# A change to a kernel

A Trainium2 kernel in raw Bass. Each change is traced through the code before it is run; then its result is given, and at the end why.

## The inputs

From the reference program:

~~~python
kernel_name = 'mk_rec_standalone_d1_rec_r8_705aee'
_drawn_inputs = setup_inputs
def setup_inputs(seed: int=0):
    np.random.seed(seed)
    _w = jnp.asarray
    def _rec_inputs():
        import jax
        import jax.numpy as jnp
        _rk = jax.random.key(seed)
        r_input = jax.random.randint(jax.random.fold_in(_rk, 1), (512, 200), 23, 149997, jnp.int32)
        return r_input
    r_input = _rec_inputs()
    def _L0_rec_setup():
        import jax, jax.numpy as jnp
        import numpy as np
        NTOKEN = 18750
        NINP = 64
        NHID = 2 * NINP
        NEDGE = 300000
        B, L = (64, 200)
        def gcn_conv(x, W, b, src, dst, n):
            h = x @ W
            deg = jnp.zeros((n,), h.dtype).at[dst].add(1.0) + 1.0
            dinv = jax.lax.rsqrt(deg)
            norm = dinv[src] * dinv[dst]
            agg = jax.ops.segment_sum(h[src] * norm[:, None], dst, num_segments=n)
            return agg + h * (dinv * dinv)[:, None] + b
        key = jax.random.key(seed)
        ks = jax.random.split(key, 8)
        def xavier(k, shape):
            scale = (2.0 / (shape[0] + shape[1])) ** 0.5
            return scale * jax.random.normal(k, shape, jnp.float32)
        emb = xavier(ks[0], (NTOKEN, NINP)).at[0].set(0.0)
        W1 = xavier(ks[1], (NINP, NHID))
        b1 = jnp.zeros((NHID,), jnp.float32)
        W2 = xavier(ks[2], (NHID, NINP))
        b2 = jnp.zeros((NINP,), jnp.float32)
        edge_index = jax.random.randint(ks[3], (2, NEDGE), 0, NTOKEN, dtype=jnp.int32).astype(jnp.int64)
        inp = jax.random.randint(ks[4], (B, L), 0, NTOKEN, dtype=jnp.int32).astype(jnp.int64)
        input_timestamp = jax.random.randint(ks[5], (B, L), 0, 37500, dtype=jnp.int32).astype(jnp.int64)
        return {'emb': emb, 'W1': W1, 'b1': b1, 'W2': W2, 'b2': b2, 'input': inp, 'input_timestamp': input_timestamp, 'edge_index': edge_index}
    _L0_rec_all = _L0_rec_setup()
    _L0_rec_in = {k: v for k, v in _L0_rec_all.items() if k in ('emb', 'W1', 'b1', 'W2', 'b2', 'input_timestamp', 'edge_index')}
    del _L0_rec_all
    return {'r_input': r_input, 'L0_rec_emb': _L0_rec_in['emb'], 'L0_rec_W1': _L0_rec_in['W1'], 'L0_rec_b1': _L0_rec_in['b1'], 'L0_rec_W2': _L0_rec_in['W2'], 'L0_rec_b2': _L0_rec_in['b2'], 'L0_rec_input_timestamp': _L0_rec_in['input_timestamp'], 'L0_rec_edge_index': _L0_rec_in['edge_index']}
def setup_inputs(seed=0):
    import zlib
    import numpy as np
    out = dict(_drawn_inputs(seed))
    spreads = {'L0_rec_b1': (0.0, 0.1), 'L0_rec_b2': (0.0, 0.1)}
    factors = {'L0_rec_emb': 8.0, 'L0_rec_W1': 8.0}
    for name, (base, spread) in spreads.items():
        noise = np.random.default_rng([zlib.crc32(name.encode()), seed]).standard_normal(out[name].shape)
        drawn = base * np.exp(spread * noise) if base else spread * noise
        out[name] = jnp.asarray(drawn.astype(out[name].dtype))
    for name, factor in factors.items():
        out[name] = (out[name] * factor).astype(out[name].dtype)
    return out
~~~

## The kernel

This version passes the check below. Parts that the changes do not touch are left out, as marked.

~~~python
# ... lines 1 to 4 stand in the diff
ALU = mybir.AluOpType
ACT = mybir.ActivationFunctionType
AX = mybir.AxisListType
F32 = mybir.dt.float32
BF16 = mybir.dt.bfloat16
I32 = mybir.dt.int32
I16 = mybir.dt.int16
P = 128
NODES, F, HID, EDGES = 18750, 64, 128, 300000
BATCH, SEQ = 512, 200
# ... lines 15 to 24 stand in the diff
NBATCH = 19
PADB = BB * NBATCH
# ... lines 27 to 29 left out
ROW = PARTS * F
ARENA = 260 * ROW
CHUNKS, SB = 5, 16
COLS = (1 << SB) // P
ALL = CHUNKS * COLS
# ... lines 35 to 46 left out
SUP, SPE, WIN = 3, 39, 3
CELLS = BLOCKS // WIN
ST = SPE * CELLS
ZB0 = SPE * SUP
ZB = BLOCKS - ZB0
ZT, ZLAST = 18, 10
DT = (ZB - 1) * ZT + ZLAST
OV, THIRD = 48, 17
OT = 3 * SPE
ZOFF = (SPE + 1) * 512 - ZB0 * P
HIGH = SPE + 1
BT = 4
NB = -(-ST // BT)
NPAIR = -(-NB // 2)
GT = -(-ST // P)
DZ, DO = GT * P, GT * P + ZT * ZB
RING = 18
# ... lines 64 to 95 stand in the diff
    line = nc.dram_tensor("line", (ALL, P), F32, kind="Internal").ap()
# ... lines 97 to 102 stand in the diff
            return ctx.enter_context(nc.sbuf_tensor(name, shape, dt))
        def sem(name):
            return ctx.enter_context(nc.semaphore(name))
# ... lines 106 to 108 left out
        acc = arena[:, PADB * ROW:PADB * ROW + 2 * PADB * F].bitcast(F32)
# ... lines 110 to 130 left out
        keys = sb("keys", [P, 2 * ALL], F32)
# ... lines 132 to 137 left out
        src_of, beyond, o_list = k_e[:, 0:P].bitcast(I32), k_e[:, P:2 * P], k_e[:, 2 * P:3 * P]
# ... lines 139 to 141 left out
        io_r = sb("io_r", [P, RT], I32)
# ... lines 143 to 173 left out
        inside = sb("inside", [P, GT + 1], F32)
        begin = sb("begin", [P, GT + 1], I32)
        bad = sb("bad", [P, GT + 4], F32)
        bad_h = sb("bad_h", [P, 1], BF16)
        flag = sb("flag", [1, 1], I32)
# ... lines 179 to 190 left out
        rowf = sb("rowf", [P, 1], F32)
        ident = sb("ident", [P, P], F32)
# ... lines 193 to 202 left out
        b1r = sb("b1r", [HID, P], F32)
        b2r = sb("b2r", [P, F], F32)
# ... lines 205 to 221 stand in the diff
        lrow = sb("lrow", [P, F], F32)
# ... lines 223 to 230 left out
        psum = [ctx.enter_context(nc.psum_tensor(f"ps{i}", [P, 512], F32)) for i in range(8)]
        pg = psum[0:2]
        py = [psum[2:4], psum[4:6]]
# ... lines 234 to 290 left out
        d_ready = sem("d_ready")
        ymm = sem("ymm")
        y_evac = sem("y_evac")
        gathered = [sem(f"gathered{u}") for u in range(RING)]
# ... lines 295 to 306 left out
        x_chain = sem("x_chain")
        held = sem("held")
# ... lines 309 to 320 left out
        tab1_out = [sem(f"tab1_out{n}") for n in range(UR)]
        tab_in = [sem(f"tab_in{n}") for n in range(4)]
# ... lines 323 to 332 stand in the diff
        out_idx = sem("out_idx")
        round_done = sem("round_done")
        put = [sem(f"put{q}") for q in range(QG)]
        block = ctx.enter_context(nc.Block())
        OH_STEP = 2 * HU - HU // 3
# ... lines 338 to 393 left out
        final, spare = cur, other
# ... lines 395 to 404 left out
        LISTED, LIST_STEP, LATE_STEP = 150, 4, 25
        LATE = [sl for sl in range(SPE) if close_batch(sl) - 3 < LISTED]
        Z_ORDER = [list(range(ZB)), [ZB - 1] + list(range(ZB - 1))]
        Z_PLACE = [[places.index(blk) for blk in range(ZB)] for places in Z_ORDER]
        def planned(layer):
# ... lines 410 to 415 left out
            if layer == 0:
                for sl in LATE:
                    at = LISTED + 4 + LATE_STEP * LATE.index(sl)
                    late[at] = sl
                    due[at] = due.get(at, []) + [("m", sl, third) for third in range(3)]
            left = [("z", blk, n) for blk in Z_ORDER[layer] for n in range(ZT if blk < ZB - 1 else ZLAST)]
# ... lines 422 to 428 stand in the diff
                    if n == (ZT if blk < ZB - 1 else ZLAST) - 1:
# ... lines 430 to 434 left out
        PLAN, MINI = zip(*(planned(layer) for layer in range(2)))
        ITEMS = [[item for now in plan for item in now] for plan in PLAN]
        FIRST_ITEM = [[sum(len(now) for now in plan[:j]) for j in range(NB + 1)] for plan in PLAN]
        NI = len(ITEMS[0])
# ... lines 439 to 447 left out
        UNITS = [units_of(layer) for layer in range(2)]
        NU = len(UNITS[0])
# ... lines 450 to 459 left out
        def rows_out(upto, n):
            return 16 * (TAB1[n] + sum(len(stores(b, blocks)) for b, blocks, _ in UNITS[1][n:upto:UR]))
        def units_for(q):
            own = [u for u, (b, n, at) in enumerate(UNITS[1]) if min(rows for _, _, rows in stores(b, n)) < GROUPS[q] * SLOT]
            return max(own) + 1
        UPTO = [units_for(q) for q in range(EG)]
        STORED_AT = [UNITS[1][upto - 1][2] + 10 for upto in UPTO]
        FILL_FROM, FILL_STEP, FILLS = 18, 2, RT // FILL
        SCATTER_AT = 2 * (FILL_FROM + FILL_STEP * FILLS) + 16
        def units_at(layer, j):
            return [(u, b, n) for u, (b, n, at) in enumerate(UNITS[layer]) if at == j]
        def ring_used(layer, u):
            return layer * len(range(u, NI, RING))
# ... lines 473 to 481 left out
        PREPARED = prep_at(GT - 1) + 6
        LIST_AT = PREPARED + 3
# ... lines 484 to 490 left out
            def add(self):
                self.eng.reg_add(self.reg, self.reg, 1)
            def value(self):
                return self.eng.snap(self.reg, min_val=0, max_val=1 << 24)
        @block.sync
        def _(sp):
# ... lines 497 to 509 left out
            for g in range(NBATCH):
# ... lines 511 to 516 stand in the diff
                sp.wait_ge(rel_ready, g + 1)
# ... lines 518 to 590 left out
        def _(pool):
# ... lines 592 to 618 left out
            def cell_rows(g):
# ... lines 620 to 623 left out
                pool.indirect_dma_start(
                    out=cell_row[:, g % 2, :], out_offset=None, in_=flat,
                    in_offset=bass.IndirectOffsetOnAxis(ap=begin[:, g:g + 1], axis=0)).then_inc(cell_in[g % 2], 16)
# ... lines 627 to 631 left out
            pool.indirect_dma_start(
                out=z_rows[0:ZB, :], out_offset=None, in_=flat,
                in_offset=bass.IndirectOffsetOnAxis(ap=begin[0:ZB, GT:GT + 1], axis=0)).then_inc(z_in, 16)
            result = out.rearrange("a b f -> (a b) f")
            def early_gather(t):
                if t == 0:
                    pool.wait_ge(picked, 1)
                    pool.wait_ge(last_in, 16 * (len(EMPTY) + 1))
                if t % OG == 0:
                    for n in range(UR):
# ... lines 642 to 655 stand in the diff
            many = None
            for layer in range(2):
# ... lines 658 to 661 left out
                else:
                    for n in range(UR):
                        pool.wait_ge(tab1_out[n], 16 * TAB1[n])
                between = {}
                if layer == 0:
                    for g in range(1, GT):
                        for at, what in ((prep_at(g) - 2, rank_rows), (prep_at(g) + 1, cell_rows)):
                            if what is cell_rows or g > 1:
                                between.setdefault(FIRST_ITEM[0][max(at, 0)] + RING, []).append((what, g))
                else:
# ... lines 672 to 680 stand in the diff
                        what(*((g, g + 1) if what is rank_rows else (g,)))
                    if kind != "z" and not listed:
# ... lines 683 to 685 left out
                    pool.wait_ge(zmm, layer * NI + i + 1)
                    pool.indirect_dma_start(
                        out=zring[:, i % RING, :], out_offset=None, in_=rows_of,
# ... lines 689 to 694 stand in the diff
                with pool.If(many >= 1):
                    pool.wait_ge(x_begin, layer + 1)
                    pool.dma_start(k_a.rearrange("p (q e) -> p q e", e=P), line.rearrange("(q p) e -> p q e", p=P)).then_inc(x_keys, 16)
                    with pool.Fori(0, ALL) as t:
                        pool.wait_ge(x_idx, t + (layer * ALL + 1))
                        pool.sem_inc(held, 1)
                        pool.indirect_dma_start(
                            out=zring[:, 0, :], out_offset=None, in_=rows_of,
                            in_offset=bass.IndirectOffsetOnAxis(ap=xsrc[:, 0:1], axis=0)).then_inc(x_got[layer], 16)
                    pool.wait_ge(x_sums, layer + 1)
                    if layer == 0:
                        for n in range(UR):
                            pool.wait_ge(tab1_out[n], 16 * TAB1[n])
                        for lo, up in PIECES:
                            pool.dma_start(table1[lo * P:up * P, :].rearrange("(b p) f -> p b f", p=P),
# ... lines 710 to 770 stand in the diff
            act.activation(first_sign[:, :], nlo[:, 0:1], ACT.Sign)
            with act.Fori(0, HALVES // HU) as i:
# ... lines 773 to 831 left out
            for layer in range(2):
                for j in range(NB + LAG):
                    if j < NB:
                        act.wait_ge(ymm, layer * NB + j - 1 + FREE)
                        for h in range(2):
                            act.wait_ge(gmm, 2 * layer * NB + 2 * j + h + 1)
# ... lines 838 to 845 left out
                    if layer == 0:
                        for u, b, n in units_at(0, j - 3):
                            act.wait_ge(unit_x, u + 1)
                            if u >= UR:
                                act.wait_ge(tab1_out[u % UR], 16 * (u // UR))
                            act.activation(xpart[:, u % UR, 0:n, 0, :], acc3[:, b:b + n, :], ACT.Copy).then_inc(unit_hi, 1)
# ... lines 852 to 863 stand in the diff
            pe.sem_inc(hist_mm, HFREE)
            pe.sem_inc(ymm, FREE)
            pe.sem_inc(zmm, RING)
            pe.wait_ge(const, 2)
            pe.wait_ge(w_in, 64)
            pe.transpose(psum[6][:, 0:F], w1s[:, :], ident[0:F, 0:F]).then_inc(setup_mm, 1)
# ... lines 870 to 926 left out
            for n, (ready, src, units) in enumerate(turns):
                pe.wait_ge(k_stage, ready - 2)
# ... lines 929 to 932 left out
                for c in range(units):
                    if c * COLS == CUT:
                        pe.wait_ge(k_stage, ready)
                    for q in range(COLS // P):
# ... lines 937 to 945 stand in the diff
            for c in range(CHUNKS):
# ... lines 947 to 951 left out
            def turn_cells(g):
# ... lines 953 to 955 left out
                pe.transpose(pt[:, 0:P], cell_row[:, g % 2, 0:P], ident[:, :]).then_inc(cell_tr, 1)
# ... lines 957 to 1031 left out
                def scatter(j, t, k):
                    c = j * BT + t
                    if c >= ST:
                        return
                    sl, w = c // CELLS, c % CELLS
                    if w == 0 and k == 0:
                        own_rows(sl)
                    mm = pe.matmul(sums(sl, k), dwin[:, j % 2, t, k * P:(k + 1) * P], grow[:, j % 2, t * ROW:(t + 1) * ROW],
                                   start=False, stop=(w == CELLS - 1 and k >= 1))
                    if k == SUP - 1 and (t == BT - 1 or c == ST - 1):
                        mm.then_inc(ymm, 1)
# ... lines 1043 to 1097 left out
        def _(dve):
# ... lines 1099 to 1102 left out
            def note(ins):
                at[0] += 1
                ins.then_inc(step, 1)
            def link(ins):
                at[0] += 1
                ins.then_inc(step, 1)
                dve.wait_ge(step, at[0])
# ... lines 1110 to 1217 left out
            def requests(n):
# ... lines 1219 to 1225 left out
                elif n == 1:
# ... lines 1227 to 1235 left out
                    link(dve.tensor_scalar(t1, t2, 9, None, ALU.logical_shift_left))
                    link(dve.tensor_scalar(t2, req[:, :], P - 1, None, ALU.bitwise_and))
# ... lines 1238 to 1259 stand in the diff
                dve.tensor_tensor(b[:, :, 1, :], a[:, :, 0, :], a[:, :, 1, :], ALU.max).then_inc(k_stage, 1)
            n_turn, came = 0, None
            for what, k, src, dst, before, wide, cut in steps:
                if before:
                    dve.wait_ge(k_stage, before)
                if what == "sign":
                    a, b = (x.rearrange("p (g j) -> p g j", j=P) for x in (src, dst))
                    dve.tensor_tensor(b, a, sgn_t[:, k:k + 1, :].to_broadcast([P, ALL // P, P]), ALU.mult).then_inc(k_stage, 1)
# ... lines 1268 to 1283 left out
                else:
                    requests(n_turn)
                    n_turn += 1
                    def came(c0, c1, n=n_turn - 1, k=k, dst=dst, rows=what == "from_l"):
                        if rows:
                            for c in range(c0, c1):
                                dve.wait_ge(turned, TURNED[n] + c + 1)
                                to, sgn = dst[:, c * COLS:(c + 1) * COLS], sgn_l[:, k - 8, :]
# ... lines 1292 to 1294 left out
                                else:
                                    dve.tensor_tensor(to, psum[c][:, 0:COLS], sgn, ALU.mult).then_inc(ev_dve, 1)
                            dve.wait_ge(ev_dve, EV[n][0] + c1)
                        else:
                            dve.wait_ge(ev_act, EV[n][1] + c1)
# ... lines 1300 to 1306 stand in the diff
            link(dve.tensor_scalar(lead[:, 1, :], leads, 16, 255, ALU.logical_shift_right, ALU.bitwise_and))
            note(dve.tensor_scalar(lead_h[:, 0, :], lead[:, 0, :], 256.0, None, ALU.mult))
# ... lines 1309 to 1362 left out
            for h in range(2):
# ... lines 1364 to 1367 left out
                link(dve.tensor_scalar(z_at[:, at_z], got_z, 15, None, ALU.logical_shift_right))
            link(dve.tensor_scalar(sidx[:, 0:ZT * ZB], sidx[:, 0:ZT * ZB], float(NODES), None, ALU.min))
# ... lines 1370 to 1396 stand in the diff
                link(dve.tensor_scalar(inside[:, GT:GT + 1], rowf[:, :], float(ZB - 1), None, ALU.is_equal))
                link(dve.tensor_scalar(bad[0:ZB, GT + 1:GT + 2], z_rows[0:ZB, ZLAST * P - 1:ZLAST * P], end[0:ZB],
                                       inside[0:ZB, GT:GT + 1], ALU.is_lt, ALU.mult))
            def prepare(j):
                for name, g in prep_steps(j):
# ... lines 1402 to 1419 stand in the diff
                    if n == 0:
# ... lines 1421 to 1446 left out
            for layer in range(2):
# ... lines 1448 to 1529 left out
                for j in range(NB):
                    dve.wait_ge(ymm, layer * NB + j - 1 + FREE)
# ... lines 1532 to 1538 left out
                    made.then_inc(d_ready, 1)
                    units_step(j)
                    if layer == 0:
# ... lines 1542 to 1580 stand in the diff
                        chain.add()
                        ins.then_inc(x_chain, 1)
                        dve.wait_ge(x_chain, chain.value())
# ... lines 1584 to 1588 left out
                    if layer == 0:
                        for n in range(UR):
                            dve.wait_ge(tab1_out[n], 16 * TAB1[n])
                        for p in range(2):
                            dve.wait_ge(srow_in[p], 16 * (len(range(p, NPAIR, 2)) + 1))
# ... lines 1594 to 1601 stand in the diff
                    for c in range(CHUNKS):
                        dve.wait_ge(x_turn, layer * CHUNKS + c + 1)
                        dve.sem_inc(held, 1)
                        key = k_a[:, c * COLS:(c + 1) * COLS].bitcast(I32)
                        to = k_b[:, c * COLS:(c + 1) * COLS]
                        t0, t1, t2, t3 = (half[:, q * COLS:(q + 1) * COLS].bitcast(I32) for q in range(4))
# ... lines 1608 to 1624 left out
                    with dve.Fori(0, ALL) as t:
# ... lines 1626 to 1639 left out
                        with dve.Fori(0, s + 1) as j:
# ... lines 1641 to 1643 left out
                            dve.tensor_scalar(xoh, colf[:, :], xblk[:, bass.ds(at_blk, 1)], xdsf[:, 0:1],
                                              ALU.add, ALU.is_equal).then_inc(x_oh, 1)
                            dve.wait_ge(x_mm, visits.value())
# ... lines 1647 to 1652 left out
                    if layer == 0:
                        then(dve.tensor_tensor(acc3, acc3, by_root, ALU.mult))
                        for a in range(PARTS):
                            then(dve.tensor_copy(xtab4[:, :, a, :], acc3))
# ... lines 1657 to 1662 stand in the diff
    import numpy as np
    import concourse.bacc as bacc
# ... lines 1665 to 1667 left out
    for name in _INS:
        a = np.ascontiguousarray(inputs[name])
        arrays["in_" + name] = a
        args.append(nc.dram_tensor("in_" + name, a.shape, mybir.dt.from_np(a.dtype), kind="ExternalInput").ap())
# ... lines 1672 to 1675 left out
~~~

## The check

Each version is built for the chip and then run in the instruction-level simulator with its race detector on. The run must end, and the outputs must be finite and agree with the reference within bounds. A version can fail by a data race, a semaphore race, a deadlock, NaN or inf, wrong values, a read of memory that it has not written, or a refusal by the build. The simulator fills memory that was never written with NaN and refuses most reads of bytes that still belong to an earlier tile. The race detector takes semaphore waits and drains, with what follows from them, as order. Queue order serves between TensorE's matmuls and transposes, except in the row-tile case below; on another engine it does not order a compute instruction's write after an earlier compute instruction's read, whatever the distance. It also counts as data races, when nothing orders them, two engines on one PSUM bank and 32-partition quadrant, reads included; two matmuls from different row tiles of one tiling mode into one bank and quadrant; and two Pool instructions in which different Q7 cores both read or both write the same 16 partitions, the cores being counted from each operand's start partition. A wait on an engine's compute instruction covers its earlier compute instructions. Most reads of SBUF or PSUM bytes last written under another tensor's name are refused, padding included.

## Change 1, to the kernel above

~~~diff
--- before.py
+++ after.py
@@ -1,4 +1,4 @@
-import math
+import struct
 from contextlib import ExitStack
 import concourse.bass as bass
 from concourse import mybir
@@ -15,10 +15,11 @@
 REQS = BATCH * SEQ
 RT = REQS // P
 LAST = NODES - 1
-OG = 10
+OG = 8
 QG = 14
 ROUND = OG * QG
 RCOLS = -(-RT // ROUND) * ROUND
+USED = 108
 FILL = 16
 BLOCKS = -(-NODES // P)
 BB = 8
@@ -64,32 +65,29 @@
 OHRING = 6
 UR = 4
 FREE_FROM = 24
-RND0, RND1 = 3, 23
+RND0, RND1 = 3, 21
 DONE8 = (RND1 - RND0) * 8
 MORE = (RT - DONE8) // 8
+WRAP = 64
+ROWTOP = 20223
 SLOT = 4 * P
 NROWS = SPE * SLOT
-EG, SG = 6, 2
-EARLY_COLS = EG * OG
-PER_PART, TOO_LATE = 100, 1e-4
+EG = 10
+PER_PART, MARGIN = 100, 11
 def slot_of(z):
     return z + z * 37 // 256
 EMPTY = [s for s in range(SPE) if s not in [slot_of(z) for z in range(ZB)]]
 LAST_AT = slot_of(ZB - 1) * SLOT + SUP * P + LAST % P
 def key_of(row):
-    bits = ((1 << 15) - 1 - row) << 10
-    return math.ldexp(1 + bits / (1 << 23), 1) if bits < 1 << 23 else math.ldexp(1 + (bits % (1 << 23)) / (1 << 23), 1 + (bits >> 23))
+    return struct.unpack("f", struct.pack("I", (ROWTOP - row) << 16))[0]
 def groups_with(column):
     for groups in range(1, SPE):
         mean = PER_PART * (groups * SLOT - sum(s < groups for s in EMPTY) * P) / NODES
-        term = total = math.exp(-mean)
-        for n in range(1, column + 1):
-            term *= mean / n
-            total += term
-        if total < TOO_LATE:
+        if mean >= column + 1 + MARGIN:
             return groups
     return SPE
 GROUPS = [groups_with((q + 1) * OG - 1) for q in range(EG)]
+COLS_OF = [range(q * OG, min((q + 1) * OG, USED)) for q in range(QG)]
 def gcn_program(nc, r_input, emb, w1, b1, w2, b2, edges, out):
     table = nc.dram_tensor("table", (PADB * P, ROW), BF16, kind="Internal").ap()
     srel = nc.dram_tensor("srel", (GT * P, P), I16, kind="Internal").ap()
@@ -97,6 +95,7 @@
     over = nc.dram_tensor("over", (GT * P, OV), F32, kind="Internal").ap()
     table1 = nc.dram_tensor("table1", (BLOCKS * P, ROW), BF16, kind="Internal").ap()
     nodes = nc.dram_tensor("nodes", (NROWS, F), F32, kind="Internal").ap()
+    dealt = nc.dram_tensor("dealt", (2 * P, DONE8), F32, kind="Internal").ap()
     ctx = ExitStack()
     with ctx:
         def sb(name, shape, dt):
@@ -205,17 +204,13 @@
         w12 = sb("w12", [P, P], F32)
         c12 = sb("c12", [P, F], F32)
         req = sb("req", [P, RT], I32)
-        eidx = sb("eidx", [P, 2, EARLY_COLS], I32)
         oidx = sb("oidx", [P, 2, ROUND], I32)
         reqkey = sb("reqkey", [P, RT], F32)
         top8 = sb("top8", [P, 8], F32)
         comp = sb("comp", [P, RCOLS], F32)
         ccol = dl[:, 0:2 * RCOLS].bitcast(I32).rearrange("p (q t) -> p q t", q=2)
-        cnt = sb("cnt", [P, 1], F32)
-        nreq = sb("nreq", [1, 3], I32)
-        nrf = sb("nrf", [1, 8], F32)
-        nmore = sb("nmore", [1, MORE + 2], F32)
-        nmore_i = sb("nmore_i", [1, 1], I32)
+        deal = comp[:, DONE8:2 * DONE8]
+        by_row = comp[:, 2 * DONE8:2 * DONE8 + ROUND]
         pbase = sb("pbase", [P, 1], F32)
         odd = sb("odd", [P, 1], F32)
         odd_i = sb("odd_i", [P, 1], I32)
@@ -323,10 +318,10 @@
         x_sums = sem("x_sums")
         x_out = sem("x_out")
         redone = sem("redone")
-        counts = sem("counts")
         picked = sem("picked")
-        counts_in = sem("counts_in")
-        count_tr = sem("count_tr")
+        deal_ready = sem("deal_ready")
+        deal_out = sem("deal_out")
+        deal_in = sem("deal_in")
         last_in = sem("last_in")
         fill_ready = sem("fill_ready")
         filled = sem("filled")
@@ -422,7 +417,8 @@
             total, given, items, wait_until = len(left) + OT, 0, [], 12 * layer
             for j in range(NB):
                 now = due.get(j, [])
-                goal = total * (j + 1) // NB if j < NB - 4 else total
+                share = (j + 1) / NB if layer == 0 else min(1.2 * (j + 1) / NB, 0.2 + 0.8 * (j + 1) / NB)
+                goal = int(total * share) if j < NB - 4 else total
                 while left and given + len(now) < goal and (left[0][2] or j >= wait_until):
                     now = now + [left.pop(0)]
                     kind, blk, n = now[-1]
@@ -511,6 +507,14 @@
                 sp.wait_ge(lo_done, g + 1)
                 sp.dma_start(table[g * BB * P:(g + 1) * BB * P, :].rearrange("(b p) f -> p b f", p=P),
                              xtab[:, g * BB * ROW:(g + 1) * BB * ROW].rearrange("p (b f) -> p b f", f=ROW)).then_inc(tab_out, 16)
+            sp.wait_ge(deal_ready, 1)
+            for n in range(2):
+                sp.dma_start(dealt[n * P:(n + 1) * P, :], deal).then_inc(deal_out, 16)
+            sp.wait_ge(deal_out, 32)
+            for lo in range(0, DONE8, WRAP):
+                n = min(WRAP, DONE8 - lo)
+                sp.dma_start(deal[:, lo:lo + n],
+                             bass.AP(tensor=dealt.tensor, offset=lo, ap=[[DONE8, P], [DONE8 + 1, n], [1, 1]])).then_inc(deal_in, 16)
             sp.wait_ge(k_stage, SORT_STEPS)
             sp.dma_start(line.rearrange("(q p) e -> p q e", p=P), final.rearrange("p (q e) -> p q e", e=P)).then_inc(line_out, 16)
             def rel_store(g):
@@ -642,14 +646,18 @@
                         pool.wait_ge(tab1_out[n], rows_out(UPTO[t // OG], n))
                 pool.indirect_dma_start(
                     out=acc[:, t * F:(t + 1) * F], out_offset=None, in_=nodes[0:GROUPS[t // OG] * SLOT, :],
-                    in_offset=bass.IndirectOffsetOnAxis(ap=eidx[:, 0, t:t + 1], axis=0)).then_inc(put[t // OG], 16)
-            def early_scatter(t):
+                    in_offset=bass.IndirectOffsetOnAxis(ap=oidx[:, 0, t:t + 1], axis=0)).then_inc(put[t // OG], 16)
+            def late_gather(t):
+                pool.indirect_dma_start(
+                    out=acc[:, t * F:(t + 1) * F], out_offset=None, in_=nodes,
+                    in_offset=bass.IndirectOffsetOnAxis(ap=oidx[:, 0, t:t + 1], axis=0)).then_inc(put[t // OG], 16)
+            def scatter(t):
                 if t == 0:
                     pool.wait_ge(filled, 16 * FILLS)
                 if t % OG == 0:
-                    pool.wait_ge(put[t // OG], 16 * OG)
+                    pool.wait_ge(put[t // OG], 16 * len(COLS_OF[t // OG]))
                 pool.indirect_dma_start(
-                    out=result, out_offset=bass.IndirectOffsetOnAxis(ap=eidx[:, 1, t:t + 1], axis=0),
+                    out=result, out_offset=bass.IndirectOffsetOnAxis(ap=oidx[:, 1, t:t + 1], axis=0),
                     in_=acc[:, t * F:(t + 1) * F], in_offset=None,
                     bounds_check=REQS - 1, oob_is_err=False).then_inc(put[t // OG], 16)
             rank_rows(1, 2)
@@ -672,9 +680,9 @@
                     for q in range(EG):
                         first = FIRST_ITEM[1][min(STORED_AT[q], NB)] + RING
                         for n in range(OG):
-                            between.setdefault(min(first + 3 * n, NI), []).append((early_gather, q * OG + n))
-                    for t in range(SG * OG):
-                        between.setdefault(min(FIRST_ITEM[1][SCATTER_AT] + RING + 4 * t, NI), []).append((early_scatter, t))
+                            between.setdefault(min(first + 2 * n, NI), []).append((early_gather, q * OG + n))
+                    for t in range(EG * OG):
+                        between.setdefault(min(FIRST_ITEM[1][SCATTER_AT] + RING + 3 * t, NI), []).append((scatter, t))
                 listed = layer > 0
                 for i, (kind, blk, n) in enumerate(ITEMS[layer]):
                     for what, g in between.get(i, []):
@@ -689,6 +697,14 @@
                         in_offset=bass.IndirectOffsetOnAxis(ap=sidx[:, col:col + 1], axis=0)).then_inc(gathered[i % RING], 16)
                 for what, g in between.get(NI, []):
                     what(g)
+                if layer:
+                    for n in range(UR):
+                        pool.wait_ge(tab1_out[n], rows_out(NU, n))
+                    for what in (late_gather, scatter):
+                        for t in range(EG * OG, USED):
+                            what(t)
+                    for q in range(QG):
+                        pool.wait_ge(put[q], 2 * 16 * len(COLS_OF[q]))
                 if layer == 0:
                     pool.wait_ge(flag_ready, 1)
                     many = pool.value_load(flag[0:1, 0:1], min_val=0, max_val=1)
@@ -710,61 +726,38 @@
                                            xtab[:, lo * ROW:up * ROW].rearrange("p (b f) -> p b f", f=ROW)).then_inc(x_out, 16)
                         pool.wait_ge(x_out, 64)
                     else:
-                        for n in range(UR):
-                            pool.wait_ge(tab1_out[n], rows_out(NU, n))
                         for b, n, rows in NODE_ROWS:
                             pool.dma_start(nodes[rows:rows + n * P, :].rearrange("(b p) f -> p b f", p=P),
                                            acc3[:, b:b + n, :]).then_inc(x_out, 16)
                         pool.wait_ge(x_out, X_ROWS)
-                        pool.wait_ge(filled, 16 * FILLS)
-                        for q in range(SG):
-                            pool.wait_ge(put[q], 2 * 16 * OG)
                         pool.dma_start(fill.rearrange("p (t f) -> p t f", f=F),
                                        nodes[LAST_AT:LAST_AT + 1, :].unsqueeze(1).to_broadcast([P, FILL, F])).then_inc(x_out, 16)
                         pool.wait_ge(x_out, X_ROWS + 16)
                         pool.dma_start(result.rearrange("(p r t) f -> p r (t f)", p=P, t=FILL),
                                        fill.unsqueeze(1).to_broadcast([P, RT // FILL, FILL * F])).then_inc(x_out, 16)
                         pool.wait_ge(x_out, X_ROWS + 32)
+                        pool.sem_inc(round_done, 1)
+                        with pool.Fori(0, RCOLS // ROUND) as r:
+                            pool.wait_ge(out_idx, r + 1)
+                            pool.sem_inc(held, 1)
+                            for t in range(ROUND):
+                                pool.indirect_dma_start(
+                                    out=acc[:, t * F:(t + 1) * F], out_offset=None, in_=nodes,
+                                    in_offset=bass.IndirectOffsetOnAxis(ap=oidx[:, 0, t:t + 1], axis=0)).then_inc(gathered[t // OG], 16)
+                            for q in range(QG):
+                                pool.wait_ge(gathered[q], (r + 1) * (16 * OG) + 16 * ring_used(2, q))
+                                pool.sem_inc(held, 1)
+                                for t in range(q * OG, (q + 1) * OG):
+                                    pool.indirect_dma_start(
+                                        out=result, out_offset=bass.IndirectOffsetOnAxis(ap=oidx[:, 1, t:t + 1], axis=0),
+                                        in_=acc[:, t * F:(t + 1) * F], in_offset=None,
+                                        bounds_check=REQS - 1, oob_is_err=False).then_inc(put[q], 16)
+                            for q in range(QG):
+                                pool.wait_ge(put[q], (r + 1) * (16 * OG) + 2 * 16 * len(COLS_OF[q]))
+                                pool.sem_inc(held, 1)
+                            pool.sem_inc(round_done, 1)
                     pool.nop()
                 pool.sem_inc(redone, 1)
-            pool.wait_ge(counts, 1)
-            most = pool.value_load(nreq[0:1, 0:1], min_val=0, max_val=RT)
-            rounds = pool.value_load(nreq[0:1, 1:2], min_val=1, max_val=RCOLS // ROUND)
-            again = pool.value_load(nreq[0:1, 2:3], min_val=0, max_val=RT)
-            pool.sem_inc(round_done, 1)
-            for n in range(UR):
-                pool.wait_ge(tab1_out[n], rows_out(NU, n))
-            pool.wait_ge(filled, 16 * FILLS)
-            for q in range(EG):
-                pool.wait_ge(put[q], 16 * OG * (2 if q < SG else 1))
-            with pool.Fori(0, rounds) as r:
-                pool.wait_ge(out_idx, r + 1)
-                pool.sem_inc(held, 1)
-                for q in range(QG):
-                    with pool.If((again if q < EG else most) > r * ROUND + q * OG):
-                        for t in range(q * OG, (q + 1) * OG):
-                            pool.indirect_dma_start(
-                                out=acc[:, t * F:(t + 1) * F], out_offset=None, in_=nodes,
-                                in_offset=bass.IndirectOffsetOnAxis(ap=oidx[:, 0, t:t + 1], axis=0)).then_inc(gathered[q], 16)
-                for q in range(EG):
-                    with pool.If(again > r * ROUND + q * OG):
-                        pool.wait_ge(gathered[q], (r + 1) * (16 * OG) + 16 * ring_used(2, q))
-                        pool.sem_inc(held, 1)
-                for q in [*range(SG, QG), *range(SG)]:
-                    with pool.If((again if q < SG else most) > r * ROUND + q * OG):
-                        if q >= EG:
-                            pool.wait_ge(gathered[q], (r + 1) * (16 * OG) + 16 * ring_used(2, q))
-                            pool.sem_inc(held, 1)
-                        for t in range(q * OG, (q + 1) * OG):
-                            pool.indirect_dma_start(
-                                out=result, out_offset=bass.IndirectOffsetOnAxis(ap=oidx[:, 1, t:t + 1], axis=0),
-                                in_=acc[:, t * F:(t + 1) * F], in_offset=None,
-                                bounds_check=REQS - 1, oob_is_err=False).then_inc(put[q], 16)
-                for q in range(QG):
-                    with pool.If((again if q < SG else most) > r * ROUND + q * OG):
-                        pool.wait_ge(put[q], (r + 1) * (16 * OG) + 16 * OG * ((q < EG) + (q < SG)))
-                        pool.sem_inc(held, 1)
-                pool.sem_inc(round_done, 1)
         @block.scalar
         def _(act):
             act.wait_ge(nlo_ready, 1)
@@ -852,12 +845,6 @@
                         for u, b, n in units_at(0, j - 5):
                             act.wait_ge(unit_res, u + 1)
                             act.activation(xpart[:, u % UR, 0:n, 1, :], b3(xres[:, u % UR, 0:n * F]), ACT.Copy).then_inc(unit_mid, 1)
-            act.wait_ge(counts, 1)
-            rounds = act.value_load(nreq[0:1, 1:2], min_val=1, max_val=RCOLS // ROUND)
-            with act.Fori(0, rounds) as r:
-                act.wait_ge(picked, 2)
-                act.wait_ge(round_done, r + 1)
-                act.copy(oidx[:, :, :], ccol[:, :, bass.ds(r * ROUND, ROUND)]).then_inc(out_idx, 1)
         @block.tensor
         def _(pe):
             visits = Count(pe, "pe_visits")
@@ -937,9 +924,6 @@
                         mm = pe.transpose(psum[c][:, q * P:(q + 1) * P],
                                           src[:, c * COLS + q * P:c * COLS + (q + 1) * P], ident[:, :])
                     mm.then_inc(turned, 1)
-                if n == RND0 + 1:
-                    pe.wait_ge(counts_in, 1)
-                    pe.transpose(psum[7][0:1, 2 * P:3 * P], cnt[:, 0:1], ident[:, :]).then_inc(count_tr, 1)
                 weigh_after(n)
             pe.wait_ge(ev_act, EV[-1][1])
             pe.wait_ge(lead_ready, 1)
@@ -1238,22 +1222,25 @@
                     link(dve.scalar_tensor_tensor(out=t1, in0=t1, scalar=float(SUP * P), in1=t2, op0=ALU.add, op1=ALU.add))
                     link(dve.tensor_scalar(reqkey[:, :], req[:, :], float(ZB0 * P), None, ALU.is_ge))
                     link(dve.copy_predicated(t0.bitcast(F32), t2, t1.bitcast(F32)))
-                    link(dve.tensor_scalar(t1, t0, -1.0, float((1 << 20) + (1 << 15) - 1), ALU.mult, ALU.add))
+                    link(dve.tensor_scalar(t1, t0, -1.0, float((1 << 20) + ROWTOP), ALU.mult, ALU.add))
                     link(dve.tensor_scalar(t0, t1, 10, None, ALU.logical_shift_left))
                     link(dve.tensor_tensor(t0, t0, io_r[:, :], ALU.bitwise_or))
                 elif n == 2:
                     link(dve.tensor_scalar(t1.bitcast(F32), req[:, :], float(LAST), None, ALU.is_lt))
-                    note(dve.tensor_reduce(cnt[:, :], t1.bitcast(F32), AX.X, ALU.add))
                     note(dve.tensor_scalar(pbase[:, :], rowf[:, :], float(RT), None, ALU.mult))
                     link(dve.tensor_tensor(reqkey[:, :], t0.bitcast(F32), t1.bitcast(F32), ALU.mult))
-                    dve.sem_inc(counts_in, 1)
                 elif n < RND1:
-                    if n == RND0 + 3:
-                        dve.wait_ge(count_tr, 1)
-                        note(dve.tensor_reduce(nrf[:, 0:1], psum[7][0:1, 2 * P:3 * P], AX.X, ALU.max))
                     eight = comp[:, (n - RND0) * 8:(n - RND0 + 1) * 8]
                     link(dve.max(eight, reqkey[:, :]))
                     link(dve.match_replace(reqkey[:, :], eight, reqkey[:, :], 0.0))
+                elif n == RND1:
+                    link(dve.tensor_scalar(deal.bitcast(I32), io_r[:, 0:DONE8], WRAP - 1, None, ALU.bitwise_and))
+                    link(dve.scalar_tensor_tensor(out=deal.bitcast(I32), in0=comp[:, 0:DONE8].bitcast(I32), scalar=6,
+                                                  in1=deal.bitcast(I32), op0=ALU.logical_shift_left, op1=ALU.bitwise_or))
+                    link(dve.scalar_tensor_tensor(out=deal, in0=comp[:, 0:DONE8], scalar=0.0, in1=deal, op0=ALU.is_gt, op1=ALU.mult))
+                    dve.sem_inc(deal_ready, 1)
+                    link(dve.max(top8[:, :], reqkey[:, :]))
+                    note(dve.tensor_scalar(bad[:, GT + 3:GT + 4], top8[:, 0:1], 0.0, None, ALU.is_gt))
             def exchange(src, dst, stride, lo, up):
                 a, b = (x[:, lo:up].rearrange("p (g t s) -> p g t s", t=2, s=stride) for x in (src, dst))
                 dve.tensor_tensor(b[:, :, 0, :], a[:, :, 0, :], a[:, :, 1, :], ALU.min).then_inc(k_stage, 1)
@@ -1300,7 +1287,7 @@
                     if not cut:
                         dve.wait_ge(ev_act, EV[n_turn][1])
                         came = None
-            assert n_turn == RND1 + 1
+            assert n_turn > RND1
             dve.wait_ge(k_stage, SORT_STEPS)
             leads = final.bitcast(I32).rearrange("p (q e) -> p q e", e=P)[:, :, 0:1].rearrange("p q e -> p (q e)")
             note(dve.tensor_scalar(lead[:, 0, :], leads, 24, None, ALU.logical_shift_right))
@@ -1370,27 +1357,38 @@
             dve.sem_inc(sources_ready, 1)
             link(dve.tensor_tensor(dl[:, DZ:DO].rearrange("p (n b) -> p n b", b=ZB), z_at.rearrange("p (n b) -> p n b", b=ZB),
                                    zbase[:, :].unsqueeze(1).to_broadcast([P, ZT, ZB]), ALU.subtract))
-            def places(keys_of, bits_of, to, t0, t1, bounds):
-                link(dve.tensor_scalar(to[:, 0, :], bits_of, 10, (1 << 15) - 1, ALU.logical_shift_right, ALU.bitwise_and))
-                link(dve.tensor_scalar(to[:, 0, :], to[:, 0, :], -1.0, float((1 << 15) - 1), ALU.mult, ALU.add))
-                for lo, up, rows in bounds:
-                    note(dve.tensor_scalar(to[:, 0, lo:up], to[:, 0, lo:up], float(rows - 1), None, ALU.min))
-                link(dve.tensor_scalar(t0.bitcast(I32), bits_of, 1023, None, ALU.bitwise_and))
-                link(dve.tensor_scalar(t1, t0.bitcast(I32), pbase[:, 0:1], None, ALU.add))
-                link(dve.tensor_scalar(t0, keys_of, 0.0, float(1 << 20), ALU.is_equal, ALU.mult))
-                link(dve.tensor_tensor(to[:, 1, :], t0, t1, ALU.add))
-                dve.sem_inc(picked, 1)
-            def early_checks():
+            def request_round(n):
+                if n == 0:
+                    dve.wait_ge(deal_in, 16 * -(-DONE8 // WRAP))
+                eight = by_row[:, n * 8:(n + 1) * 8]
+                link(dve.max(eight, deal))
+                link(dve.match_replace(deal, eight, deal, 0.0))
+            def request_checks():
                 for q in range(EG):
-                    bound_q = key_of(GROUPS[q] * SLOT - 1)
-                    of = comp[:, q * OG:(q + 1) * OG]
-                    note(dve.scalar_tensor_tensor(out=beyond[:, q * OG:(q + 1) * OG], in0=of, scalar=bound_q, in1=of,
+                    of = by_row[:, q * OG:(q + 1) * OG]
+                    note(dve.scalar_tensor_tensor(out=beyond[:, q * OG:(q + 1) * OG], in0=of, scalar=key_of(GROUPS[q] * SLOT - 1), in1=of,
                                                   op0=ALU.is_lt, op1=ALU.mult))
                 dve.wait_ge(step, at[0])
-                link(dve.tensor_reduce(inside[:, 1:2], beyond[:, 0:EARLY_COLS], AX.X, ALU.max))
-                link(dve.tensor_scalar(bad[:, GT + 3:GT + 4], inside[:, 1:2], 0.0, None, ALU.is_gt))
-                link(dve.tensor_scalar(inside[0:1, 1:2], nrf[:, 0:1], float(ROUND), None, ALU.is_gt))
-                link(dve.tensor_tensor(bad[0:1, GT + 3:GT + 4], bad[0:1, GT + 3:GT + 4], inside[0:1, 1:2], ALU.max))
+                link(dve.tensor_reduce(inside[:, 1:2], beyond[:, 0:EG * OG], AX.X, ALU.max))
+                link(dve.tensor_tensor(inside[:, 1:2], inside[:, 1:2], by_row[:, USED:USED + 1], ALU.max))
+                link(dve.scalar_tensor_tensor(out=bad[:, GT + 3:GT + 4], in0=inside[:, 1:2], scalar=0.0, in1=bad[:, GT + 3:GT + 4],
+                                              op0=ALU.is_gt, op1=ALU.max))
+            def request_places():
+                bits, t0, t1 = by_row.bitcast(I32), src_of[:, 0:ROUND], beyond[:, 0:ROUND]
+                link(dve.tensor_scalar(oidx[:, 0, :], bits, 16, None, ALU.logical_shift_right))
+                link(dve.tensor_scalar(oidx[:, 0, :], oidx[:, 0, :], -1.0, float(ROWTOP), ALU.mult, ALU.add))
+                for q in range(EG):
+                    note(dve.tensor_scalar(oidx[:, 0, q * OG:(q + 1) * OG], oidx[:, 0, q * OG:(q + 1) * OG],
+                                           float(GROUPS[q] * SLOT - 1), None, ALU.min))
+                note(dve.tensor_scalar(oidx[:, 0, EG * OG:ROUND], oidx[:, 0, EG * OG:ROUND], float(NROWS - 1), None, ALU.min))
+                link(dve.tensor_scalar(t0, bits, WRAP - 1, None, ALU.bitwise_and))
+                link(dve.tensor_scalar(t0, t0, rowf[:, 0:1], None, ALU.add))
+                link(dve.tensor_scalar(t0, t0, P - 1, None, ALU.bitwise_and))
+                link(dve.tensor_scalar(t1.bitcast(I32), bits, 6, 1023, ALU.logical_shift_right, ALU.bitwise_and))
+                link(dve.scalar_tensor_tensor(out=t1, in0=t0, scalar=float(RT), in1=t1.bitcast(I32), op0=ALU.mult, op1=ALU.add))
+                link(dve.tensor_scalar(t0.bitcast(F32), by_row, 0.0, float(1 << 20), ALU.is_equal, ALU.mult))
+                link(dve.tensor_tensor(oidx[:, 1, :], t0.bitcast(F32), t1, ALU.add))
+                dve.sem_inc(picked, 1)
             def z_checks():
                 end = behind[:, GT:GT + 1].bitcast(F32)
                 link(dve.tensor_scalar(bad[0:ZB, GT:GT + 1], z_rows[0:ZB, ZT * P - 1:ZT * P], end[0:ZB], None, ALU.is_lt))
@@ -1402,18 +1400,19 @@
                     {"begin": begins, "rel": sources, "dst": targets}[name](g)
                 if j == RANKED + 1:
                     rows_by_act(EARLY, GT, 2 * GT)
-                if j == LIST_AT - 6:
-                    places(comp[:, 0:EARLY_COLS], comp[:, 0:EARLY_COLS].bitcast(I32), eidx[:, :, :],
-                           src_of[:, 0:EARLY_COLS].bitcast(F32), beyond[:, 0:EARLY_COLS],
-                           [(q * OG, (q + 1) * OG, GROUPS[q] * SLOT) for q in range(EG)])
-                if j == LIST_AT - 5:
-                    early_checks()
                 if j == LIST_AT - 4:
                     z_checks()
                 if j == LIST_AT - 3:
                     link(dve.memset(o_rows, 0.0))
                     dve.sem_inc(o_clear, 1)
                     dve.sem_inc(over_ready, 1)
+                n, odd_batch = divmod(j - LIST_AT - 2, LIST_STEP)
+                if odd_batch == 0 and 0 <= n < QG:
+                    request_round(n)
+                if odd_batch == 0 and n == QG:
+                    request_checks()
+                if odd_batch == 0 and n == QG + 1:
+                    request_places()
                 n, odd_batch = divmod(j - LIST_AT - 4, LIST_STEP)
                 if odd_batch == 0 and 0 <= n < 17:
                     eight = o_list[0:OT, n * 8:(n + 1) * 8] if n < 16 else top8[0:OT, :]
@@ -1542,39 +1541,11 @@
                         prepare(j)
                     if j % 2 == 0 and j // 2 + 1 < NPAIR:
                         s_build(j // 2 + 1)
-                    if layer and j == NB - 1:
-                        dve.wait_ge(d_ready, 2 * NB)
-                        cb = comp[:, 0:RCOLS].bitcast(I32)
-                        half_ring = WIN * BT * P
-                        t0, t1 = keys[:, half_ring:half_ring + RCOLS], keys[:, 2 * ALL - RCOLS:2 * ALL]
-                        places(comp[:, 0:RCOLS], cb, ccol, t0, t1, [(0, RCOLS, NROWS)])
                 dve.wait_ge(ymm, (layer + 1) * NB + FREE)
                 taken_out(NB - 2, NB)
                 for j in range(NB, NB + LAG):
                     units_step(j)
                 if layer == 0:
-                    note(dve.tensor_copy(nreq[:, 0:1], nrf[:, 0:1]))
-                    link(dve.tensor_scalar(nrf[:, 1:1 + RCOLS // ROUND], io_r[0:1, 0:RCOLS // ROUND], float(ROUND), nrf[:, 0:1],
-                                           ALU.mult, ALU.is_lt))
-                    link(dve.tensor_reduce(nrf[:, 7:8], nrf[:, 1:1 + RCOLS // ROUND], AX.X, ALU.add))
-                    link(dve.tensor_scalar(nreq[:, 1:2], nrf[:, 7:8], 1.0, None, ALU.max))
-                    link(dve.tensor_scalar(nmore[:, 0:MORE], io_r[0:1, 0:MORE], 8.0, float(DONE8), ALU.mult, ALU.add))
-                    link(dve.tensor_scalar(nmore[:, 0:MORE], nmore[:, 0:MORE], nrf[:, 0:1], None, ALU.is_lt))
-                    link(dve.tensor_reduce(nmore[:, MORE:MORE + 1], nmore[:, 0:MORE], AX.X, ALU.add))
-                    link(dve.tensor_scalar(nmore_i[:, :], nmore[:, MORE:MORE + 1], 1.0, None, ALU.max))
-                    link(dve.tensor_tensor(nreq[:, 2:3], nreq[:, 0:1], flag[:, :], ALU.mult))
-                    dve.sem_inc(counts, 1)
-                    more = dve.value_load(nmore_i[0:1, 0:1], min_val=1, max_val=MORE)
-                    with dve.Fori(0, more) as r:
-                        chain.add()
-                        dve.max(top8[:, :], reqkey[:, :]).then_inc(x_chain, 1)
-                        dve.wait_ge(x_chain, chain.value())
-                        chain.add()
-                        dve.match_replace(reqkey[:, :], top8[:, :], reqkey[:, :], 0.0).then_inc(x_chain, 1)
-                        dve.wait_ge(x_chain, chain.value())
-                        chain.add()
-                        dve.tensor_copy(comp[:, bass.ds(r * 8 + DONE8, 8)], top8[:, :]).then_inc(x_chain, 1)
-                        dve.wait_ge(x_chain, chain.value())
                     many = dve.value_load(flag[0:1, 0:1], min_val=0, max_val=1)
                 with dve.If(many >= 1):
                     def then(ins):
@@ -1594,8 +1565,8 @@
                     else:
                         for n in range(UR):
                             dve.wait_ge(tab1_out[n], rows_out(NU, n))
-                        for q in range(EG):
-                            dve.wait_ge(put[q], 16 * OG * (2 if q < SG else 1))
+                        for q in range(QG):
+                            dve.wait_ge(put[q], 2 * 16 * len(COLS_OF[q]))
                     then(dve.tensor_tensor(acc3, xtab4[:, :, 0, :], xtab4[:, :, 1, :], ALU.add))
                     then(dve.tensor_tensor(acc3, acc3, xtab4[:, :, 2, :], ALU.add))
                     dve.sem_inc(x_begin, 1)
@@ -1657,6 +1628,23 @@
                             if a < PARTS - 1:
                                 then(dve.tensor_tensor(acc3, acc3, xtab4[:, :, a, :], ALU.subtract))
                     dve.sem_inc(x_sums, 1)
+                    if layer:
+                        with dve.Fori(0, MORE) as r:
+                            then(dve.max(top8[:, :], reqkey[:, :]))
+                            then(dve.match_replace(reqkey[:, :], top8[:, :], reqkey[:, :], 0.0))
+                            then(dve.tensor_copy(comp[:, bass.ds(r * 8 + DONE8, 8)], top8[:, :]))
+                        bits, t0, t1 = comp[:, :].bitcast(I32), keys[:, 0:RCOLS], keys[:, RCOLS:2 * RCOLS]
+                        then(dve.tensor_scalar(ccol[:, 0, :], bits, 10, (1 << 15) - 1, ALU.logical_shift_right, ALU.bitwise_and))
+                        then(dve.tensor_scalar(ccol[:, 0, :], ccol[:, 0, :], -1.0, float(ROWTOP), ALU.mult, ALU.add))
+                        then(dve.tensor_scalar(ccol[:, 0, :], ccol[:, 0, :], float(NROWS - 1), None, ALU.min))
+                        then(dve.tensor_scalar(t0.bitcast(I32), bits, 1023, None, ALU.bitwise_and))
+                        then(dve.tensor_scalar(t1, t0.bitcast(I32), pbase[:, 0:1], None, ALU.add))
+                        then(dve.tensor_scalar(t0, comp[:, :], 0.0, float(1 << 20), ALU.is_equal, ALU.mult))
+                        then(dve.tensor_tensor(ccol[:, 1, :], t0, t1, ALU.add))
+                        with dve.Fori(0, RCOLS // ROUND) as r:
+                            dve.wait_ge(round_done, r + 1)
+                            dve.sem_inc(held, 1)
+                            dve.tensor_copy(oidx[:, :, :], ccol[:, :, bass.ds(r * ROUND, ROUND)]).then_inc(out_idx, 1)
                     dve.nop()
 _INS = ["r_input", "L0_rec_emb", "L0_rec_W1", "L0_rec_b1", "L0_rec_W2", "L0_rec_b2", "L0_rec_edge_index"]
 def kernel(**inputs):
~~~

### Trace

1. Hunks in order.
- Header: `OG` 10 to 8, `USED = 108`, `RND1` 21, `WRAP`, `ROWTOP`, `EG = 10`; new `key_of`, `groups_with`, `COLS_OF`.
- DRAM `dealt`; `eidx`, `cnt`, `nreq`, `nrf`, `nmore` removed; `deal`, `by_row` are views of `comp`.
- Semaphores: `counts`, `counts_in`, `count_tr` replaced by `deal_ready`, `deal_out`, `deal_in`.
- `planned`: front-loaded `share` in layer 1.
- SP: stores `deal` twice, reads it back diagonally.
- Pool: `early_gather`, `late_gather`, `scatter` on `oidx`; new `between` keys; the final rounds move into the fallback.
- ACT: `oidx` copy loop removed. PE: count transpose removed.
- DVE: deal keys at `n == RND1`; `request_round`, `request_checks`, `request_places` in `prepare`; counting removed; fallback loop added.

2. Sizes. `RT` = 800, `ROUND` = 112, `RCOLS` = 896, `DONE8` = 18*8 = 144, `MORE` = 82, and 144+656 = 800. `deal` is comp columns 144:288 and `by_row` is 288:400. `ccol` needs 1792 words of `dl`; `DZ` = 1920. These fit.

3. Is the key arithmetic exact? The key before the shift is (2^20 + 20223 - row)<<10 | t. Shifted left by 6, the top bit (2^36) drops out, leaving (20223-row)<<16 | t<<6 | c&63. The largest row, 19967, gives 256<<16 = 0x01000000, a normal float; row 0 gives 0x4EFF0000, finite. An empty entry is multiplied by 0. The decode shifts 16 for the row, takes bits 6 to 15 for t and the low six bits for the source. Keys in one partition differ, since equal c&63 means one source partition and different t. Closed.

4. Does the diagonal read stay inside `dealt`? Element (p, i) is at `lo + 144p + 145i`, row p+i, column lo+i. Chunks are 64, 64, 16; the last row is 127+63 = 190 of 256, the last column 143. Both copies are stored, and `deal_out` 32 precedes the overwrite of `deal`. `deal_in` reaches 48, and DVE waits 16*3 = 48. `deal_ready` follows a `link`, so the data are complete. Closed.

5. Are `top8`, `src_of` and `beyond` free? `request_places` runs at `LIST_AT` + 62, before the last `o_list` round at `LIST_AT` + 68. Part of the list code is left out, so whether it uses `beyond` at n = 0 cannot be told.

6. Does `early_gather` overwrite live `acc`? Column t covers block t, slot t//3. `GROUPS[0]` has mean >= 19, about 7 groups, above slot 2; `GROUPS[9]` is above slot 26. The `tab1_out` wait covers those stores. `late_gather` waits for all units. Closed.

7. Pool issues gathers and scatters from one instruction stream, placed by item keys. Can a `scatter` stand ahead of the gathers it waits for? It runs `pool.wait_ge(put[t // OG], 16 * len(COLS_OF[t // OG]))`, 128, for t a multiple of 8, and only this Pool stream issues the eight gathers that raise `put[q]` to 128. So for each q, the key of gather 8q+7 must be no later than that of scatter 8q.

8. Item numbers. `BLOCKS` = 147, `ZB0` = 117, `ZB` = 30, `CELLS` = 49, `ST` = 1911, `NB` = 478. z items are 29*18+10 = 532, plus `OT` = 117, so `NI` = 649. `FILLS` = 50, so `SCATTER_AT` = 2*(18+100)+16 = 252. The goal after batch 251 is int(649*(0.2+0.8*252/478)) = 403, apart from a small overshoot by due items. Thus scatter t has key about 403+18+3t: t = 0 at 421, t = 24 at 493, t = 56 at 589, t = 72 at 637.

9. Gather keys. `EMPTY` is [7, 15, 23, 31, 34..38]. For q = 3 the mean must be >= 43: 16 groups give 42.3, 17 give 45.05, so `GROUPS[3]` = 17. Slot 16 closes at batch 208; with the added 10 the first item is about 368+18, the last gather about 400, before 493. The low q are safe.

10. For q = 9 the mean must be >= 91: 34 groups give 90.1, 35 give 92.2, so `GROUPS[9]` = 35. Slot 34 ends at cell 1714, batch 428. Even with a unit at batch 429, `STORED_AT` is 439, and the goal there is int(649*0.93473) = 606. The last gather has key 606+18+14 = 638, already past 637. This alone is tight, since an overshoot of due items could move `FIRST_ITEM[1][252]`.

11. z blocks tighten it. `units_for` takes every unit whose smallest row is below 35*512 = 17920. Block z = 28 has `slot_of(28)` = 28+4 = 32, row 32*512+384 = 16768, so its unit counts. `Z_ORDER[1]` puts 28 last, so it needs all 532 z items. At batch j the issued z items are about 129.8+1.086j less about 0.245j overflow items, reaching 532 only near the end of the layer. With the added 10, `STORED_AT[9]` is past `NB` and its gathers all land on key `NI` = 649. Scatter 72 is at 637.

12. Is q = 9 alone? For q = 8, `GROUPS[8]` = 32 includes z = 27 (slot 30), needing 514 z items, near batch 457; its gathers land at or near `NI`, while scatter 64 is at 613. For q = 7, `GROUPS[7]` = 29 includes z = 25 (slot 28), 478 items, near batch 414. Its gathers begin near 590+18 = 608, while scatter 56 is at 589. A small overshoot cannot bridge that.

13. What happens at item 589? If Pool gets as far as `scatter(56)`, it waits for `put[7]` >= 128 and has issued none of gathers 56 to 63. No other engine raises `put`. Pool therefore stops issuing the zring gathers that PE consumes; PE, DVE and SP stall behind it. The earlier code scattered only `SG * OG` = 20 early columns and had no such pairing for late ones.

14. Removed blocks: the ACT wait on `counts` and the PE wait on `counts_in` go together with their increments; `picked` now needs only 1. No orphan wait is left there.

15. Weighing. Left-out definitions of `units_of` and `close_batch` leave the exact unit batches open, but a unit cannot be stored before its z items or its cells are done. Such a self-wait lies on Pool's own program order, so it would happen on every schedule, ahead of any output. The forecast is a hang in layer 1.

Verdict before the run: it deadlocks (chance of passing: 27 in 100).

### Result

The version was refused by the build.

~~~text
ValueError: Your last dimension for dealt ap.ap=[[144, 128], [145, 64]] isn't contiguous! This results in O(n) DMAs for 1 element each. Fix or silence with `dma_start(..., allow_slow_non_contiguous=True)` or `with nc.allow_non_contiguous_dma(reason=...)`, which add [1, 1] padding
  line 1661, in kernel: gcn_program(nc, *args, out)
  line 491, in gcn_program: @block.sync
  line 516, in _: sp.dma_start(deal[:, lo:lo + n],
~~~

## Trying a fix

The build refuses the first read of `dealt`, whose pattern is `[[144, 128], [145, 64]]`: the step inside a partition is `DONE8 + 1` = 145, and the trailing `[1, 1]` counts for nothing. The change's `bass.AP` line moves every column by its own shift, so no two words are neighbours. A repair needs contiguous runs but must still mix partitions. Columns 36 apart can share a shift: stored side by side, they give 36 runs of four words, `[[144, 128], [148, 36], [1, 4]]`. The low key bits then name the shift, below 64, so `request_places` decodes them unchanged. Arranging this where `deal` is built needs no further tile. The same hunk family hides what steps 7 to 12 found: a `scatter` key may precede its gathers' keys, so that key is bounded too.

~~~diff
--- before.py
+++ after.py
@@ -70,4 +70,6 @@
 MORE = (RT - DONE8) // 8
 WRAP = 64
+RUN = 4
+SHIFTS = DONE8 // RUN
 ROWTOP = 20223
 SLOT = 4 * P
@@ -512,8 +514,6 @@
                 sp.dma_start(dealt[n * P:(n + 1) * P, :], deal).then_inc(deal_out, 16)
             sp.wait_ge(deal_out, 32)
-            for lo in range(0, DONE8, WRAP):
-                n = min(WRAP, DONE8 - lo)
-                sp.dma_start(deal[:, lo:lo + n],
-                             bass.AP(tensor=dealt.tensor, offset=lo, ap=[[DONE8, P], [DONE8 + 1, n], [1, 1]])).then_inc(deal_in, 16)
+            sp.dma_start(deal.rearrange("p (g h) -> p g h", h=RUN),
+                         bass.AP(tensor=dealt.tensor, offset=0, ap=[[DONE8, P], [DONE8 + RUN, SHIFTS], [1, RUN]])).then_inc(deal_in, 16)
             sp.wait_ge(k_stage, SORT_STEPS)
             sp.dma_start(line.rearrange("(q p) e -> p q e", p=P), final.rearrange("p (q e) -> p q e", e=P)).then_inc(line_out, 16)
@@ -683,5 +683,6 @@
                             between.setdefault(min(first + 2 * n, NI), []).append((early_gather, q * OG + n))
                     for t in range(EG * OG):
-                        between.setdefault(min(FIRST_ITEM[1][SCATTER_AT] + RING + 3 * t, NI), []).append((scatter, t))
+                        came_at = FIRST_ITEM[1][min(STORED_AT[t // OG], NB)] + RING + 2 * (OG - 1)
+                        between.setdefault(min(max(FIRST_ITEM[1][SCATTER_AT] + RING + 3 * t, came_at), NI), []).append((scatter, t))
                 listed = layer > 0
                 for i, (kind, blk, n) in enumerate(ITEMS[layer]):
@@ -1235,8 +1236,12 @@
                     link(dve.match_replace(reqkey[:, :], eight, reqkey[:, :], 0.0))
                 elif n == RND1:
-                    link(dve.tensor_scalar(deal.bitcast(I32), io_r[:, 0:DONE8], WRAP - 1, None, ALU.bitwise_and))
-                    link(dve.scalar_tensor_tensor(out=deal.bitcast(I32), in0=comp[:, 0:DONE8].bitcast(I32), scalar=6,
-                                                  in1=deal.bitcast(I32), op0=ALU.logical_shift_left, op1=ALU.bitwise_or))
-                    link(dve.scalar_tensor_tensor(out=deal, in0=comp[:, 0:DONE8], scalar=0.0, in1=deal, op0=ALU.is_gt, op1=ALU.mult))
+                    deal_i = deal.bitcast(I32).rearrange("p (g h) -> p h g", h=RUN)
+                    deal_f = deal.rearrange("p (g h) -> p h g", h=RUN)
+                    comp_i = comp[:, 0:DONE8].bitcast(I32).rearrange("p (h g) -> p h g", h=RUN)
+                    comp_f = comp[:, 0:DONE8].rearrange("p (h g) -> p h g", h=RUN)
+                    link(dve.scalar_tensor_tensor(out=deal_i, in0=comp_i, scalar=6,
+                                                  in1=io_r[:, 0:SHIFTS].unsqueeze(1).to_broadcast([P, RUN, SHIFTS]),
+                                                  op0=ALU.logical_shift_left, op1=ALU.bitwise_or))
+                    link(dve.scalar_tensor_tensor(out=deal_f, in0=comp_f, scalar=0.0, in1=deal_f, op0=ALU.is_gt, op1=ALU.mult))
                     dve.sem_inc(deal_ready, 1)
                     link(dve.max(top8[:, :], reqkey[:, :]))
@@ -1360,5 +1365,5 @@
             def request_round(n):
                 if n == 0:
-                    dve.wait_ge(deal_in, 16 * -(-DONE8 // WRAP))
+                    dve.wait_ge(deal_in, 16)
                 eight = by_row[:, n * 8:(n + 1) * 8]
                 link(dve.max(eight, deal))
~~~

The last dimension is now four contiguous words, and the furthest read is word 127*144 + 35*148 + 3 = 23471 of 36864. One load raises `deal_in` to 16, which DVE awaits. Keys stay distinct, since one shift names one source partition. The gathers of a group now always precede its scatters. New risk lies in the three-dimensional operands of `scalar_tensor_tensor`; older risks are its integer immediate and faults in code the build had not reached. Chance of passing: 57 in 100.

The patched version passed the check.

The run confirms that four-word runs build and give right values; the patched version was not run on a chip. The patch cures the fault for the check and keeps the deal across partitions, but columns 36 apart now share a source partition. It was not so that change 1 moved every column by its own shift: its chunks restart at each multiple of 64, so columns 64 apart already shared one. Nor were contiguous runs the only repair, since the message also offers to allow the strided transfer explicitly. The bound on the `scatter` keys puts them at or after the last gather key of their group whatever the left-out `units_of` gives; whether the old keys were too early rests partly on `units_of`. No run tested that hunk alone, so it is not proven, nor is the hang it guards against.

## Why change 1 failed

The rule comes from the message: in raw Bass, a strided last dimension of a DMA's access pattern is refused unless the transfer is explicitly allowed. The DMA page of the Trainium skill gives the cost behind it: a strided last dim lowers to one descriptor per element. The pattern's addresses were valid, so its bounds could not reveal the fault. Before the change there was no diagonal load to refuse.

On a chip. The build refuses this version, so no program exists and nothing reaches a chip.

The trace in hindsight. Step 4 went wrong. It took up the diagonal read and asked only "Does the diagonal read stay inside `dealt`?", checked rows, columns and `deal_in`, and closed. It took a pattern that stays in bounds for one that builds. The printed `[DONE8 + 1, n], [1, 1]` shows runs of one element. The build comes before any run, so this had to rank above the hang.

The hang of steps 7 to 13 was not reached, because the version was refused first. Its order argument is plausible: `scatter` waits on `put`, which only Pool's own gathers raise to that count. The patched version also bounds the `scatter` keys, so its pass does not tell whether the old keys hang. The batch estimates in steps 11 and 12 rest on `units_of` and are not confirmed. Step 15 is wrong to place the hang "ahead of any output": by the keys of step 8, the scatters before t = 48 stand ahead of item 589 and write to `result`, as the fills that scatter 0 waits for do.

Step 14 omits that the ACT loop also waited on `round_done`, and that its wait on `picked` was for 2; both went with the loop.

To carry over. To a raw Bass kernel this applies: when a change adds a DMA with a hand-built access pattern on a DRAM tensor, read the step of its last dimension with a count above 1 as well as its bounds: a strided last dimension, such as the step of 145 here, is refused unless explicitly allowed, and a trailing [1, 1] written by hand did not satisfy the builder here.
